# Slot placement of the one-time message-weight products, the order of the normalisation work on the Scalar engine, and the layout of one GpSimd line

A Trainium2 kernel in raw Bass, reviewed for correctness before it was run.

## The reference

~~~python
import numpy as np
import jax
import jax.numpy as jnp
def _softmax(x, axis=-1):
    return jax.nn.softmax(x, axis=axis)
def _gelu(x):
    return jax.nn.gelu(x, approximate=True)
def _silu(x):
    return jax.nn.silu(x)
def _sigmoid(x):
    return jax.nn.sigmoid(x)
def _layernorm(x, axis=-1, eps=1e-05):
    m = jnp.mean(x, axis=axis, keepdims=True)
    v = jnp.var(x, axis=axis, keepdims=True)
    return (x - m) / jnp.sqrt(v + eps)
def _scatter_add(tgt, idx, src, axis=0):
    return tgt.at[idx].add(src)
def _segment_sum(src, seg, n):
    return jax.ops.segment_sum(src, seg, n)
kernel_name = 'mk_adj_resnorm_d2_adj_r2_f43791'
def setup_inputs(seed: int=0):
    np.random.seed(seed)
    _w = jnp.asarray
    def _rec_inputs():
        import jax
        import jax.numpy as jnp
        _gk = jax.random.key(seed)
        x = 7.22e-05 + 1 * jax.random.normal(jax.random.fold_in(_gk, 1), (128, 128, 128), jnp.float32)
        _a = jax.random.bernoulli(jax.random.fold_in(_gk, 2), 0.0625, (128, 128, 128))
        _a = jnp.logical_or(_a, jnp.swapaxes(_a, -1, -2))
        _a = jnp.logical_or(_a, jnp.eye(128, dtype=bool))
        _af = _a.astype(jnp.float32)
        _af = _af * jax.random.uniform(jax.random.fold_in(_gk, 3), (128, 128, 128), jnp.float32, 0.05, 1)
        adj = _af
        _nm = jnp.ones((128, 128), dtype=bool)
        nodemask = jnp.where(_nm, 1.0, 0.0).astype(jnp.float32)
        return (x, adj, nodemask)
    x, adj, nodemask = _rec_inputs()
    def _L0_gnn_setup():
        import jax, jax.numpy as jnp
        import numpy as np
        B, N, F, OUT = (32, 512, 128, 128)
        key = jax.random.key(seed)
        k1, k2, k3, k4, k5 = jax.random.split(key, 5)
        x = jax.random.normal(k1, (B, N, F), dtype=jnp.float32)
        adjacency_matrix = jax.random.uniform(k2, (B, N, N), dtype=jnp.float32)
        alpha = jax.random.uniform(k3, (1,), dtype=jnp.float32)
        W = jax.random.normal(k4, (OUT, F), dtype=jnp.float32) * (1.0 / np.sqrt(F))
        b = jax.random.normal(k5, (OUT,), dtype=jnp.float32) * 0.01
        return {'x': x, 'adjacency_matrix': adjacency_matrix, 'alpha': alpha, 'W': W, 'b': b}
    _L0_gnn_all = _L0_gnn_setup()
    _L0_gnn_in = {k: v for k, v in _L0_gnn_all.items() if k in ('alpha', 'W', 'b')}
    del _L0_gnn_all
    def _L1_gnn_setup():
        import jax, jax.numpy as jnp
        import numpy as np
        B, N, D, C, L = (64, 256, 128, 128, 5)
        EDGE_P = 0.02
        def _gru_cell(m, h, w_ih, w_hh, b_ih, b_hh):
            gi = m @ w_ih.T + b_ih
            gh = h @ w_hh.T + b_hh
            i_r, i_z, i_n = jnp.split(gi, 3, axis=-1)
            h_r, h_z, h_n = jnp.split(gh, 3, axis=-1)
            r = jax.nn.sigmoid(i_r + h_r)
            z = jax.nn.sigmoid(i_z + h_z)
            n = jnp.tanh(i_n + r * h_n)
            return (1.0 - z) * n + z * h
        key = jax.random.key(seed)
        ks = jax.random.split(key, 8)
        x = jax.random.normal(ks[0], (B, N, D), dtype=jnp.float32)
        adj = (jax.random.uniform(ks[1], (B, N, N)) < EDGE_P).astype(jnp.float32)
        mask = jnp.ones((B, N), dtype=jnp.float32)
        s = 1.0 / np.sqrt(C).astype(np.float32)
        weight = jax.random.uniform(ks[2], (L, C, C), minval=-s, maxval=s, dtype=jnp.float32)
        w_ih = jax.random.uniform(ks[3], (3 * C, C), minval=-s, maxval=s, dtype=jnp.float32)
        w_hh = jax.random.uniform(ks[4], (3 * C, C), minval=-s, maxval=s, dtype=jnp.float32)
        b_ih = jax.random.uniform(ks[5], (3 * C,), minval=-s, maxval=s, dtype=jnp.float32)
        b_hh = jax.random.uniform(ks[6], (3 * C,), minval=-s, maxval=s, dtype=jnp.float32)
        return dict(x=x, adj=adj, mask=mask, weight=weight, w_ih=w_ih, w_hh=w_hh, b_ih=b_ih, b_hh=b_hh)
    _L1_gnn_all = _L1_gnn_setup()
    _L1_gnn_in = {k: v for k, v in _L1_gnn_all.items() if k in ('weight', 'w_ih', 'w_hh', 'b_ih', 'b_hh')}
    del _L1_gnn_all
    return {'x': x, 'adj': adj, 'nodemask': nodemask, 'L0_gnn_alpha': _L0_gnn_in['alpha'], 'L0_gnn_W': _L0_gnn_in['W'], 'L0_gnn_b': _L0_gnn_in['b'], 'L1_gnn_weight': _L1_gnn_in['weight'], 'L1_gnn_w_ih': _L1_gnn_in['w_ih'], 'L1_gnn_w_hh': _L1_gnn_in['w_hh'], 'L1_gnn_b_ih': _L1_gnn_in['b_ih'], 'L1_gnn_b_hh': _L1_gnn_in['b_hh']}
def reference(x, adj, nodemask, L0_gnn_alpha, L0_gnn_W, L0_gnn_b, L1_gnn_weight, L1_gnn_w_ih, L1_gnn_w_hh, L1_gnn_b_ih, L1_gnn_b_hh):
    import jax
    import jax.numpy as jnp
    def _L0_gnn_ref(x, adjacency_matrix, alpha, W, b):
        import jax, jax.numpy as jnp
        import numpy as np
        B, N, F, OUT = (32, 512, 128, 128)
        A = adjacency_matrix * alpha[0] + jnp.eye(adjacency_matrix.shape[1], dtype=adjacency_matrix.dtype)
        d = jnp.power(A.sum(axis=2), -0.5)
        norm_A = d[:, :, None] * A * d[:, None, :]
        h = jnp.einsum('bij,bjf->bif', norm_A, x)
        return jax.nn.relu(jnp.einsum('bnf,of->bno', h, W) + b)
    def _L1_gnn_ref(x, adj, mask, weight, w_ih, w_hh, b_ih, b_hh):
        import jax, jax.numpy as jnp
        import numpy as np
        B, N, D, C, L = (64, 256, 128, 128, 5)
        EDGE_P = 0.02
        def _gru_cell(m, h, w_ih, w_hh, b_ih, b_hh):
            gi = m @ w_ih.T + b_ih
            gh = h @ w_hh.T + b_hh
            i_r, i_z, i_n = jnp.split(gi, 3, axis=-1)
            h_r, h_z, h_n = jnp.split(gh, 3, axis=-1)
            r = jax.nn.sigmoid(i_r + h_r)
            z = jax.nn.sigmoid(i_z + h_z)
            n = jnp.tanh(i_n + r * h_n)
            return (1.0 - z) * n + z * h
        A = (adj != 0).astype(x.dtype)
        h = x
        for l in range(weight.shape[0]):
            m = jnp.einsum('bnd,de->bne', h, weight[l])
            agg = jnp.einsum('bij,bid->bjd', A, m)
            h = _gru_cell(agg, h, w_ih, w_hh, b_ih, b_hh)
        return h * mask[..., None]
    x = _layernorm(x + _L0_gnn_ref(x, adj, L0_gnn_alpha, L0_gnn_W, L0_gnn_b), axis=-1)
    x = _layernorm(x + _L1_gnn_ref(x, adj, nodemask, L1_gnn_weight, L1_gnn_w_ih, L1_gnn_w_hh, L1_gnn_b_ih, L1_gnn_b_hh), axis=-1)
    return x
_drawn_inputs = setup_inputs
def setup_inputs(seed=0):
    import zlib
    import numpy as np
    out = dict(_drawn_inputs(seed))
    spreads = {}
    factors = {}
    for name, (base, spread) in spreads.items():
        noise = np.random.default_rng([zlib.crc32(name.encode()), seed]).standard_normal(out[name].shape)
        drawn = base * np.exp(spread * noise) if base else spread * noise
        out[name] = jnp.asarray(drawn.astype(out[name].dtype))
    for name, factor in factors.items():
        out[name] = (out[name] * factor).astype(out[name].dtype)
    return out
~~~

## The kernel before

This version passed the check below.

~~~python
from contextlib import ExitStack
import concourse.bass as bass
from concourse import mybir
P = 128
QUADS = 4
BATCH = 4
COLS = BATCH * P
MESSAGE_SCALE = 1024.0
EPS = 1e-5
F32 = mybir.dt.float32
F32R = mybir.dt.float32r
F16 = mybir.dt.float16
ALU = mybir.AluOpType
ACT = mybir.ActivationFunctionType
AX_X = mybir.AxisListType.X
def resnorm_graph_kernel(nc, x, adj, nodemask, alpha, w0, b0, weight, w_ih, w_hh, b_ih, b_hh, out):
    GRAPHS, NODES, FEATS = x.shape
    LAYERS = weight.shape[0]
    GATES = w_ih.shape[0] // FEATS
    assert NODES == P and FEATS == P and GRAPHS == P and GATES == 3
    NQ = GRAPHS // BATCH
    GROUPS = NQ // QUADS
    STEPS = LAYERS * QUADS
    assert GROUPS * QUADS == NQ and GROUPS % 2 == 0 and LAYERS == 5
    x_v = x.rearrange("(m b) n f -> m n b f", b=BATCH)
    adj_v = adj.rearrange("(m b) i j -> m i b j", b=BATCH)
    out_v = out.rearrange("(m b) n f -> m n b f", b=BATCH)
    with ExitStack() as ctx:
        def sb(name, shape, dt=F32):
            return ctx.enter_context(nc.sbuf_tensor(name, shape, dt))
        def sem(name):
            return ctx.enter_context(nc.semaphore(name))
        ident = sb("ident", [P, P])
        w_ih_in = sb("w_ih_in", [P, GATES, P])
        w_hh_in = sb("w_hh_in", [P, GATES, P])
        weight_in = sb("weight_in", [P, LAYERS, P])
        w0_in = sb("w0_in", [P, P])
        mask_in = sb("mask_in", [P, P])
        bias_in = sb("bias_in", [P, P])
        alpha_col = sb("alpha_col", [P, 1])
        b0_rows = sb("b0_rows", [P, P])
        w_ihT = sb("w_ihT", [P, GATES * P])
        weightT = sb("weightT", [P, LAYERS, P])
        miscT = sb("miscT", [P, 3, P])
        w0T, maskT, biasT = (miscT[:, i, :] for i in range(3))
        w_hh_hi = sb("w_hh_hi", [P, GATES * P], F32R)
        w_hh_lo = sb("w_hh_lo", [P, GATES * P], F32R)
        msg_hi = sb("msg_hi", [P, LAYERS, GATES * P], F32R)
        msg_lo = sb("msg_lo", [P, LAYERS, GATES * P], F32R)
        bias_rz = sb("bias_rz", [P, 2])
        eps_tile = sb("eps_tile", [P, BATCH])
        minus_half = sb("minus_half", [P, BATCH])
        adj_raw = sb("adj_raw", [P, QUADS, COLS])
        x_raw = sb("x_raw", [P, QUADS, COLS])
        deg_sum = sb("deg_sum", [P, BATCH])
        deg = sb("deg", [P, BATCH])
        d_inv = sb("d_inv", [P, QUADS, BATCH])
        xd = sb("xd", [P, 2, COLS])
        normT = sb("normT", [P, 2, COLS])
        convT = sb("convT", [P, COLS])
        y0 = sb("y0", [P, COLS])
        s0 = sb("s0", [P, QUADS, COLS])
        adj01 = sb("adj01", [P, 2, QUADS, COLS], F16)
        x1 = sb("x1", [P, 2, QUADS, COLS])
        stats0 = sb("stats0", [P, BATCH, 6])
        mv0 = sb("mv0", [P, QUADS, BATCH, 2])
        ve0 = sb("ve0", [P, QUADS, BATCH])
        rstd0 = sb("rstd0", [P, QUADS, BATCH])
        shift0 = sb("shift0", [P, QUADS, BATCH])
        h = sb("h", [P, QUADS, COLS])
        h_hi = sb("h_hi", [P, QUADS, COLS], F32R)
        h_lo = sb("h_lo", [P, QUADS, COLS], F32R)
        half = sb("half", [P, 2, 2, COLS], F16)
        nat = sb("nat", [P, 2, 2, COLS], F16)
        agg_hi = sb("agg_hi", [P, 2, COLS], F32R)
        agg_lo = sb("agg_lo", [P, 2, COLS], F32R)
        r_gate = sb("r_gate", [P, COLS])
        z_gate = sb("z_gate", [P, COLS])
        cand = sb("cand", [P, COLS])
        n_gate = sb("n_gate", [P, 2, COLS])
        diff = sb("diff", [P, COLS])
        w = sb("w", [P, QUADS, COLS])
        stats1 = sb("stats1", [P, BATCH, 6])
        mv1 = sb("mv1", [P, QUADS, BATCH, 2])
        ve1 = sb("ve1", [P, QUADS, BATCH])
        rstd1 = sb("rstd1", [P, QUADS, BATCH])
        shift1 = sb("shift1", [P, QUADS, BATCH])
        names = ("ps_t", "ps_agg", "ps_r", "ps_z", "ps_in", "ps_hn", "ps_a", "ps_b")
        ps_t, ps_agg, ps_r, ps_z, ps_in, ps_hn, ps_a, ps_b = (
            ctx.enter_context(nc.psum_tensor(name, [P, COLS], F32)) for name in names)
        bias_zeroed = sem("bias_zeroed")
        consts_set = sem("consts_set")
        ident_set = sem("ident_set")
        first_in = sem("first_in")
        scalars_in = sem("scalars_in")
        weights_in = sem("weights_in")
        misc_turned = sem("misc_turned")
        misc_set = sem("misc_set")
        biases_set = sem("biases_set")
        weights_turned = sem("weights_turned")
        turned_set = sem("turned_set")
        w_hh_hi_set = sem("w_hh_hi_set")
        w_hh_lo_set = sem("w_hh_lo_set")
        msg_mm = sem("msg_mm")
        msg_hi_set = sem("msg_hi_set")
        msg_lo_set = sem("msg_lo_set")
        adj_in = [sem(f"adj_in{q}") for q in range(QUADS)]
        x_in = [sem(f"x_in{q}") for q in range(QUADS)]
        deg_sum_done = sem("deg_sum_done")
        deg_done = sem("deg_done")
        adj01_done = sem("adj01_done")
        d_inv_done = sem("d_inv_done")
        xd_done = sem("xd_done")
        adjT_mm = sem("adjT_mm")
        normT_done = sem("normT_done")
        conv_mm = sem("conv_mm")
        convT_done = sem("convT_done")
        lin_mm = sem("lin_mm")
        y0_done = sem("y0_done")
        s0_done = sem("s0_done")
        mv0_done = sem("mv0_done")
        ve0_done = sem("ve0_done")
        rstd0_done = sem("rstd0_done")
        shift0_done = sem("shift0_done")
        x1_done = sem("x1_done")
        half_hi_done = sem("half_hi_done")
        half_lo_done = sem("half_lo_done")
        turn_asked = sem("turn_asked")
        nat_in = [sem(f"nat_in{i}") for i in range(2)]
        agg_mm = sem("agg_mm")
        agg_hi_done = sem("agg_hi_done")
        agg_lo_done = sem("agg_lo_done")
        r_mm = sem("r_mm")
        hn_mm = sem("hn_mm")
        in_mm = sem("in_mm")
        z_mm = sem("z_mm")
        r_done = sem("r_done")
        z_done = sem("z_done")
        rh_done = sem("rh_done")
        cand_done = sem("cand_done")
        n_done = sem("n_done")
        diff_done = sem("diff_done")
        zdiff_done = sem("zdiff_done")
        h_done = sem("h_done")
        h_hi_done = sem("h_hi_done")
        h_lo_done = sem("h_lo_done")
        first_turn_mm = sem("first_turn_mm")
        h0_done = sem("h0_done")
        nat0_hi_done = sem("nat0_hi_done")
        nat0_lo_done = sem("nat0_lo_done")
        last_turn_mm = sem("last_turn_mm")
        w_done = sem("w_done")
        mv1_done = sem("mv1_done")
        ve1_done = sem("ve1_done")
        rstd1_done = sem("rstd1_done")
        shift1_done = sem("shift1_done")
        out_done = sem("out_done")
        stored = [sem(f"stored{q}") for q in range(QUADS)]
        block = ctx.enter_context(nc.Block())
        def quad_cols(b):
            return slice(b * P, (b + 1) * P)
        def by_graph(ap):
            return ap.rearrange("p (b c) -> p b c", b=BATCH)
        def wait(engine, semaphore, count):
            if not isinstance(count, int) or count > 0:
                engine.wait_ge(semaphore, count)
        def over_groups(engine, group):
            group(-1, 1, False, False, True)
            group(0, 0, False, True, True)
            with engine.Fori(0, (GROUPS - 2) // 2) as i:
                group(2 * i + 1, 1, True, True, True)
                group(2 * i + 2, 0, True, True, True)
            group(GROUPS - 1, 1, True, True, False)
            group(GROUPS, 0, True, False, False)
        def there(s, before, here, after):
            return before if s < 0 else here if s < STEPS else after
        def half_count(g, s):
            s, g = s % STEPS, g + s // STEPS
            return (STEPS - QUADS) * g + s - QUADS + 1
        def nat_count(g, s):
            s, g = s % STEPS, g + s // STEPS
            return 16 * ((STEPS - QUADS) // 2 * g + (s - QUADS) // 2 + 1)
        def quad_at(s, phase, pace):
            k, rest = divmod(s - phase, pace)
            return k if rest == 0 and 0 <= k < QUADS else None
        DEGREE, SCALE, SPREAD, LINEAR, RESIDUAL, STATS, RSTD, NORMED = range(8)
        FIRST_L0 = STEPS - QUADS - NORMED
        TURN_SLOT, MESSAGE_SLOT = FIRST_L0 + 3, FIRST_L0 + 6
        def next_at(s, phase, here):
            return quad_at(s, phase, QUADS) if here else quad_at(s, phase + FIRST_L0, 1)
        LAST_STATS, LAST_RSTD, LAST_NORMED = 2, 3, 4
        def last_at(s, phase, here):
            return quad_at(s, phase, QUADS) if here else quad_at(s, max(0, phase - LAST_RSTD), 1)
        def adjT_bank(here):
            return ps_a if here else ps_in
        MSG_BANKS = (ps_z, ps_t, ps_r, ps_agg, ps_hn)
        def first_group(before, here):
            return not before and here
        def setup_slot(s, slot, before, here):
            return not before and not here and s == slot
        @block.sync
        def _(sp):
            def load(m, k):
                wait(sp, adjT_mm, m - QUADS + 1)
                wait(sp, adj01_done, m - QUADS + 1)
                sp.dma_start(by_graph(adj_raw[:, k, :]), adj_v[m]).then_inc(adj_in[k], 16)
                wait(sp, s0_done, m - QUADS + 1)
                sp.dma_start(by_graph(x_raw[:, k, :]), x_v[m]).then_inc(x_in[k], 16)
            def group(g, par, before, here, after, more):
                for s in range(STEPS):
                    n = STEPS * g + s
                    s2 = s + 2
                    if s2 % STEPS >= QUADS and there(s2, before, here, after):
                        wait(sp, half_lo_done, half_count(g, s2))
                        sp.sem_inc(turn_asked, 1)
                        sp.dma_start_transpose(
                            nat[:, s2 % 2, :, :].rearrange("p t (b f) -> p (t b) f", f=P),
                            half[:, s2 % 2, :, :].rearrange("p t c -> p (t c)")).then_inc(nat_in[s2 % 2], 16)
                    k = last_at(s, LAST_NORMED + 1, here)
                    if before and k is not None:
                        m = QUADS * (g - 1) + k
                        wait(sp, out_done, m + 1)
                        sp.dma_start(out_v[m], by_graph(w[:, k, :])).then_inc(stored[k], 16)
                    k = next_at(s, RESIDUAL + 1, here)
                    if more and k is not None:
                        load(QUADS * (g + 2) + k, k)
            for k in range(QUADS):
                load(k, k)
            group(-1, 1, False, False, True, True)
            group(0, 0, False, True, True, True)
            with sp.Fori(0, (GROUPS - 4) // 2) as i:
                group(2 * i + 1, 1, True, True, True, True)
                group(2 * i + 2, 0, True, True, True, True)
            for g in range(GROUPS - 3, GROUPS + 1):
                group(g, g % 2, True, g < GROUPS, g < GROUPS - 1, g < GROUPS - 2)
            for q in range(QUADS):
                sp.wait_ge(stored[q], 16 * GROUPS)
        @block.tensor
        def _(pe):
            pe.wait_ge(ident_set, 2)
            pe.wait_ge(first_in, 16 * 4)
            for i, a in enumerate((w0_in, mask_in, bias_in)):
                last = nc.tensor.transpose(ps_z[:, quad_cols(i)], a[:], ident[:])
            last.then_inc(misc_turned, 1)
            def turn_weights():
                pe.wait_ge(weights_in, 16 * 3)
                turns = [(ps_r, g, w_ih_in[:, g, :]) for g in range(GATES)]
                turns += [(ps_hn, g, w_hh_in[:, g, :]) for g in range(GATES)]
                turns += [(ps_hn, GATES, weight_in[:, LAYERS - 1, :])]
                turns += [(ps_agg, l, weight_in[:, l, :]) for l in range(LAYERS - 1)]
                for bank, i, a in turns:
                    last = nc.tensor.transpose(bank[:, quad_cols(i)], a, ident[:])
                last.then_inc(weights_turned, 1)
            def message_weights():
                pe.wait_ge(misc_set, 1)
                pe.wait_ge(turned_set, 3)
                pe.wait_ge(w_hh_lo_set, 1)
                for l, bank in enumerate(MSG_BANKS):
                    nc.tensor.matmul(bank[:, 0:GATES * P], weightT[:, l, :], w_ihT[:], start=True, stop=True)\
                        .then_inc(msg_mm, 1)
            def product(bank, weights, moving, start, stop):
                (w_hi, w_lo), (m_hi, m_lo) = weights, moving
                nc.tensor.matmul(bank[:], w_lo, m_hi, start=start, stop=False)
                nc.tensor.matmul(bank[:], w_hi, m_lo, start=False, stop=False)
                return nc.tensor.matmul(bank[:], w_hi, m_hi, start=False, stop=stop)
            def group(g, par, before, here, after):
                for s in range(STEPS):
                    n = STEPS * g + s
                    q, l = s % QUADS, s // QUADS
                    s1, s2 = s + 1, s + 2
                    state = (h_hi[:, q, :], h_lo[:, q, :])
                    msgs = (agg_hi[:, s % 2, :], agg_lo[:, s % 2, :])
                    def w_state(gate):
                        return w_hh_hi[:, quad_cols(gate)], w_hh_lo[:, quad_cols(gate)]
                    def w_msgs(gate):
                        return msg_hi[:, l, quad_cols(gate)], msg_lo[:, l, quad_cols(gate)]
                    if setup_slot(s, TURN_SLOT, before, here):
                        turn_weights()
                    if setup_slot(s, MESSAGE_SLOT, before, here):
                        message_weights()
                    if here:
                        if first_group(before, here) and s == 0:
                            pe.wait_ge(msg_lo_set, LAYERS)
                        wait(pe, h_hi_done, n + 1)
                        wait(pe, h_lo_done, n + 1)
                        wait(pe, r_done, n)
                        product(ps_r, w_state(0), state, True, False)
                        wait(pe, agg_hi_done, n + 1)
                        wait(pe, agg_lo_done, n + 1)
                        product(ps_r, w_msgs(0), msgs, False, True).then_inc(r_mm, 1)
                    if here:
                        wait(pe, rh_done, n)
                        product(ps_hn, w_state(2), state, True, True).then_inc(hn_mm, 1)
                    if there(s1, before, here, after):
                        if s1 % STEPS < QUADS:
                            wait(pe, nat0_hi_done, QUADS * (g + s1 // STEPS) + s1 % STEPS + 1)
                            wait(pe, nat0_lo_done, QUADS * (g + s1 // STEPS) + s1 % STEPS + 1)
                        else:
                            pe.wait_ge(nat_in[s1 % 2], nat_count(g, s1))
                        wait(pe, adj01_done, QUADS * (g + s1 // STEPS) + s1 % QUADS + 1)
                        wait(pe, agg_lo_done, n + 1)
                        for b in range(BATCH):
                            edges = adj01[:, (par + s1 // STEPS) % 2, s1 % QUADS, quad_cols(b)]
                            nc.tensor.matmul(ps_agg[:, quad_cols(b)], nat[:, s1 % 2, 1, quad_cols(b)], edges,
                                             start=True, stop=False)
                            last = nc.tensor.matmul(ps_agg[:, quad_cols(b)], nat[:, s1 % 2, 0, quad_cols(b)], edges,
                                                    start=False, stop=True)
                        last.then_inc(agg_mm, 1)
                    q2, l2 = s2 % QUADS, s2 % STEPS // QUADS
                    g2 = g + s2 // STEPS
                    if l2 == 0 and (before if s2 < STEPS else here):
                        wait(pe, h_done, n + 2 - QUADS + 1)
                        wait(pe, w_done, QUADS * (g2 - 1) + q2)
                        wait(pe, convT_done, QUADS * (g2 + 1) if there(s2, before, here, after) else NQ)
                        for b in range(BATCH):
                            last = nc.tensor.transpose(ps_b[:, quad_cols(b)], h[:, q2, quad_cols(b)], ident[:])
                        last.then_inc(last_turn_mm, 1)
                    if l2 == 0 and there(s2, before, here, after):
                        m = QUADS * g2 + q2
                        wait(pe, x1_done, m + 1)
                        wait(pe, h0_done, m)
                        for b in range(BATCH):
                            last = nc.tensor.transpose(ps_t[:, quad_cols(b)],
                                                       x1[:, (par + s2 // STEPS) % 2, q2, quad_cols(b)], ident[:])
                        last.then_inc(first_turn_mm, 1)
                    k = next_at(s, LINEAR, here)
                    if after and k is not None:
                        m = QUADS * (g + 1) + k
                        wait(pe, xd_done, m + 1)
                        wait(pe, normT_done, m + 1)
                        wait(pe, convT_done, m)
                        if before:
                            wait(pe, w_done, QUADS * g)
                        for b in range(BATCH):
                            last = nc.tensor.matmul(ps_b[:, quad_cols(b)], xd[:, k % 2, quad_cols(b)],
                                                    normT[:, k % 2, quad_cols(b)], start=True, stop=True)
                        last.then_inc(conv_mm, 1)
                    if here:
                        wait(pe, cand_done, n)
                        product(ps_in, w_msgs(2), msgs, True, True).then_inc(in_mm, 1)
                    k = next_at(s, SCALE, here)
                    if after and k is not None:
                        m = QUADS * (g + 1) + k
                        pe.wait_ge(adj_in[k], 16 * (g + 2))
                        wait(pe, y0_done if here else normT_done, m)
                        for b in range(BATCH):
                            last = nc.tensor.transpose(adjT_bank(here)[:, quad_cols(b)], adj_raw[:, k, quad_cols(b)],
                                                       ident[:])
                        last.then_inc(adjT_mm, 1)
                    if here:
                        wait(pe, z_done, n)
                        product(ps_z, w_state(1), state, True, False)
                        product(ps_z, w_msgs(1), msgs, False, True).then_inc(z_mm, 1)
                    k = next_at(s, LINEAR, here)
                    if after and k is not None:
                        wait(pe, convT_done, QUADS * (g + 1) + k + 1)
                        wait(pe, y0_done, QUADS * (g + 1) + k)
                        if first_group(before, True) and k == 0:
                            pe.wait_ge(misc_set, 1)
                        for b in range(BATCH):
                            last = nc.tensor.matmul(ps_a[:, quad_cols(b)], convT[:, quad_cols(b)], w0T,
                                                    start=True, stop=True)
                        last.then_inc(lin_mm, 1)
            over_groups(pe, group)
        @block.scalar
        def _(act):
            act.dma_start(w0_in[:], w0).then_inc(first_in, 16)
            act.dma_start(mask_in[:], nodemask).then_inc(first_in, 16)
            act.wait_ge(bias_zeroed, 1)
            act.dma_start(bias_in[0:GATES, :], b_ih.rearrange("(g c) -> g c", g=GATES)).then_inc(first_in, 16)
            act.dma_start(bias_in[GATES:2 * GATES, :], b_hh.rearrange("(g c) -> g c", g=GATES)).then_inc(first_in, 16)
            act.dma_start(w_ih_in[:], w_ih.rearrange("(g c) e -> c g e", g=GATES)).then_inc(weights_in, 16)
            act.dma_start(weight_in[:], weight.rearrange("l d e -> d l e")).then_inc(weights_in, 16)
            act.dma_start(w_hh_in[:], w_hh.rearrange("(g c) e -> c g e", g=GATES)).then_inc(weights_in, 16)
            def turn_weights():
                act.wait_ge(weights_turned, 1)
                nc.scalar.activation(w_ihT[:], ps_r[:, 0:GATES * P], ACT.Copy).then_inc(turned_set, 1)
                nc.scalar.activation(w_hh_hi[:], ps_hn[:, 0:GATES * P], ACT.Copy).then_inc(w_hh_hi_set, 1)
                nc.scalar.activation(weightT[:, 0:LAYERS - 1, :].rearrange("p l d -> p (l d)"), ps_agg[:],
                                     ACT.Copy).then_inc(turned_set, 1)
                act.wait_ge(w_hh_lo_set, 1)
                nc.scalar.activation(weightT[:, LAYERS - 1, :], ps_hn[:, GATES * P:], ACT.Copy)\
                    .then_inc(turned_set, 1)
            def message_weights():
                for l, bank in enumerate(MSG_BANKS):
                    act.wait_ge(msg_mm, l + 1)
                    nc.scalar.activation(msg_hi[:, l, :], bank[:, 0:GATES * P], ACT.Copy,
                                         scale=1.0 / MESSAGE_SCALE).then_inc(msg_hi_set, 1)
            def group(g, par, before, here, after):
                for s in range(STEPS):
                    n = STEPS * g + s
                    s2, s1 = s + 2, s + 1
                    q2, l2 = s2 % QUADS, s2 % STEPS // QUADS
                    par2 = (par + s2 // STEPS) % 2
                    k0 = next_at(s, NORMED, here) if after else None
                    k1 = last_at(s, LAST_NORMED, here) if before else None
                    def normed(graphs):
                        last0 = last1 = None
                        for b in graphs:
                            if k0 is not None:
                                wait(act, shift0_done, QUADS * (g + 1) + k0 + 1)
                                last0 = nc.scalar.activation(
                                    x1[:, 1 - par, k0, quad_cols(b)], s0[:, k0, quad_cols(b)], ACT.Identity,
                                    bias=shift0[:, k0, b:b + 1], scale=rstd0[:, k0, b:b + 1])
                            if k1 is not None:
                                wait(act, shift1_done, QUADS * (g - 1) + k1 + 1)
                                last1 = nc.scalar.activation(
                                    w[:, k1, quad_cols(b)], w[:, k1, quad_cols(b)], ACT.Identity,
                                    bias=shift1[:, k1, b:b + 1], scale=rstd1[:, k1, b:b + 1])
                        return last0, last1
                    if setup_slot(s, TURN_SLOT, before, here):
                        turn_weights()
                    if setup_slot(s, MESSAGE_SLOT, before, here):
                        message_weights()
                    if first_group(before, here) and s == 0:
                        act.wait_ge(biases_set, 1)
                    if l2 > 0 and there(s2, before, here, after):
                        wait(act, h_done, n + 2 - QUADS + 1)
                        if s >= QUADS:
                            act.wait_ge(nat_in[s % 2], nat_count(g, s))
                        nc.scalar.activation(half[:, s2 % 2, 0, :], h[:, q2, :], ACT.Copy,
                                             scale=MESSAGE_SCALE).then_inc(half_hi_done, 1)
                    if there(s - 1, before, here, after):
                        wait(act, z_mm, n)
                        wait(act, zdiff_done, n - 1)
                        nc.scalar.activation(z_gate[:], ps_z[:], ACT.Sigmoid, bias=bias_rz[:, 1:2]).then_inc(z_done, 1)
                    if here:
                        wait(act, r_mm, n + 1)
                        wait(act, rh_done, n)
                        nc.scalar.activation(r_gate[:], ps_r[:], ACT.Sigmoid, bias=bias_rz[:, 0:1]).then_inc(r_done, 1)
                    if there(s1, before, here, after):
                        wait(act, agg_mm, n + 2)
                        wait(act, z_mm, n)
                        nc.scalar.activation(agg_hi[:, s1 % 2, :], ps_agg[:], ACT.Copy).then_inc(agg_hi_done, 1)
                    k = next_at(s, LINEAR, here)
                    if after and k is not None:
                        m = QUADS * (g + 1) + k
                        wait(act, conv_mm, m + 1)
                        wait(act, lin_mm, m)
                        nc.scalar.activation(convT[:], ps_b[:], ACT.Copy).then_inc(convT_done, 1)
                    normed(range(BATCH // 2))
                    if l2 == 0 and there(s2, before, here, after):
                        m = QUADS * (g + s2 // STEPS) + q2
                        wait(act, agg_mm, n + 1)
                        wait(act, x1_done, m + 1)
                        nc.scalar.activation(nat[:, s2 % 2, 0, :], x1[:, par2, q2, :], ACT.Copy,
                                             scale=MESSAGE_SCALE).then_inc(nat0_hi_done, 1)
                        wait(act, first_turn_mm, m + 1)
                        wait(act, h_done, n + 2 - QUADS + 1)
                        nc.scalar.activation(h[:, q2, :], ps_t[:], ACT.Copy).then_inc(h0_done, 1)
                    if there(s2, before, here, after):
                        if l2 == 0:
                            wait(act, h0_done, QUADS * (g + s2 // STEPS) + q2 + 1)
                        else:
                            wait(act, h_done, n + 2 - QUADS + 1)
                        nc.scalar.activation(h_hi[:, q2, :], h[:, q2, :], ACT.Copy).then_inc(h_hi_done, 1)
                    if here:
                        wait(act, cand_done, n + 1)
                        wait(act, h_done, n - 1)
                        nc.scalar.activation(n_gate[:, s % 2, :], cand[:], ACT.Tanh,
                                             bias=biasT[:, 2:3]).then_inc(n_done, 1)
                    last0, last1 = normed(range(BATCH // 2, BATCH))
                    if k0 is not None:
                        last0.then_inc(x1_done, 1)
                    if k1 is not None:
                        last1.then_inc(out_done, 1)
            over_groups(act, group)
        @block.vector
        def _(dve):
            dve.wait_ge(misc_turned, 1)
            nc.vector.tensor_copy(miscT[:].rearrange("p i c -> p (i c)"), ps_z[:, 0:3 * P]).then_inc(misc_set, 1)
            dve.wait_ge(misc_set, 1)
            nc.vector.tensor_tensor(bias_rz[:], biasT[:, 0:2], biasT[:, GATES:GATES + 2], ALU.add)\
                .then_inc(biases_set, 1)
            dve.wait_ge(scalars_in, 16 * 2)
            def turn_weights():
                dve.wait_ge(w_hh_hi_set, 1)
                nc.vector.tensor_tensor(w_hh_lo[:], ps_hn[:, 0:GATES * P], w_hh_hi[:].bitcast(F32), ALU.subtract)\
                    .then_inc(w_hh_lo_set, 1)
            def message_weights():
                for l, bank in enumerate(MSG_BANKS):
                    dve.wait_ge(msg_hi_set, l + 1)
                    nc.vector.scalar_tensor_tensor(msg_lo[:, l, :], bank[:, 0:GATES * P], 1.0 / MESSAGE_SCALE,
                                                   msg_hi[:, l, :].bitcast(F32), ALU.mult, ALU.subtract)\
                        .then_inc(msg_lo_set, 1)
            def norm_stats(src, stats):
                for b in range(BATCH):
                    nc.vector.bn_stats(stats[:, b, :], src[:, quad_cols(b)])
            def norm_aggregate(stats, mv, mv_sem):
                dve.drain()
                for b in range(BATCH):
                    last = nc.vector.bn_aggr(mv[:, b, :], stats[:, b, :])
                last.then_inc(mv_sem, 1)
            def group(g, par, before, here, after):
                for s in range(STEPS):
                    n = STEPS * g + s
                    s2, s1 = s + 2, s + 1
                    q2, l2 = s2 % QUADS, s2 % STEPS // QUADS
                    g2 = g + s2 // STEPS
                    par2 = (par + s2 // STEPS) % 2
                    def next_quad(phase):
                        return next_at(s, phase, here) if after else None
                    def into_s0(k):
                        m = QUADS * (g + 1) + k
                        wait(dve, y0_done, m + 1)
                        dve.wait_ge(x_in[k], 16 * (g + 2))
                        wait(dve, x1_done, m - QUADS + 1)
                        nc.vector.scalar_tensor_tensor(s0[:, k, :], y0[:], 0.0, x_raw[:, k, :], ALU.max, ALU.add)\
                            .then_inc(s0_done, 1)
                    def residual(k):
                        m = QUADS * (g + 1) + k
                        wait(dve, s0_done, m)
                        wait(dve, lin_mm, m + 1)
                        for b in range(BATCH):
                            last = nc.vector.scalar_tensor_tensor(y0[:, quad_cols(b)], ps_a[:, quad_cols(b)],
                                                                  d_inv[:, k, b:b + 1], b0_rows[:], ALU.mult, ALU.add)
                        last.then_inc(y0_done, 1)
                        if not here:
                            into_s0(k)
                    def scale(k):
                        m = QUADS * (g + 1) + k
                        wait(dve, adjT_mm, m + 1)
                        wait(dve, conv_mm, m - 1)
                        nc.vector.scalar_tensor_tensor(
                            by_graph(normT[:, k % 2, :]), by_graph(adjT_bank(here)[:]), alpha_col[:],
                            ident[:].unsqueeze(1).to_broadcast([P, BATCH, P]), ALU.mult, ALU.add)\
                            .then_inc(normT_done, 1)
                    def statistics(k):
                        wait(dve, s0_done, QUADS * (g + 1) + k + 1)
                        wait(dve, mv0_done, QUADS * (g + 1) + k)
                        norm_stats(s0[:, k, :], stats0)
                        if not here:
                            norm_aggregate(stats0, mv0[:, k, :, :], mv0_done)
                    def degree(k):
                        m = QUADS * (g + 1) + k
                        dve.wait_ge(adj_in[k], 16 * (g + 2))
                        wait(dve, deg_done, m)
                        nc.vector.reduce_sum(deg_sum[:], by_graph(adj_raw[:, k, :]), axis=AX_X)\
                            .then_inc(deg_sum_done, 1)
                        wait(dve, d_inv_done, m)
                        wait(dve, deg_sum_done, m + 1)
                        nc.vector.tensor_scalar(deg[:], deg_sum[:], alpha_col[:], 1.0, ALU.mult, ALU.add)\
                            .then_inc(deg_done, 1)
                    def pattern(k):
                        wait(dve, agg_mm, STEPS * g)
                        nc.vector.tensor_scalar(adj01[:, 1 - par, k, :], adj_raw[:, k, :], 0.0, None,
                                                ALU.not_equal).then_inc(adj01_done, 1)
                    def last_statistics():
                        k = last_at(s, LAST_STATS, here)
                        if before and k is not None:
                            if k > 0:
                                dve.wait_ge(mv1_done, QUADS * (g - 1) + k)
                            norm_stats(w[:, k, :], stats1)
                            norm_aggregate(stats1, mv1[:, k, :, :], mv1_done)
                    if setup_slot(s, TURN_SLOT, before, here):
                        turn_weights()
                    if setup_slot(s, MESSAGE_SLOT, before, here):
                        message_weights()
                    if not here:
                        last_statistics()
                    k = next_at(s, NORMED, here)
                    if after and k is not None:
                        wait(dve, rstd0_done, QUADS * (g + 1) + k + 1)
                        nc.vector.scalar_tensor_tensor(shift0[:, k, :], mv0[:, k, :, 0], -1.0,
                                                       rstd0[:, k, :], ALU.mult, ALU.mult)\
                            .then_inc(shift0_done, 1)
                    k = last_at(s, LAST_NORMED, here)
                    if before and k is not None:
                        wait(dve, rstd1_done, QUADS * (g - 1) + k + 1)
                        nc.vector.scalar_tensor_tensor(shift1[:, k, :], mv1[:, k, :, 0], -1.0,
                                                       rstd1[:, k, :], ALU.mult, ALU.mult)\
                            .then_inc(shift1_done, 1)
                    if l2 > 0 and there(s2, before, here, after):
                        wait(dve, half_hi_done, half_count(g, s2))
                        nc.vector.scalar_tensor_tensor(half[:, s2 % 2, 1, :], h[:, q2, :], MESSAGE_SCALE,
                                                       half[:, s2 % 2, 0, :], ALU.mult, ALU.subtract)\
                            .then_inc(half_lo_done, 1)
                    if after and here:
                        if next_quad(RESIDUAL + 1) is not None:
                            into_s0(next_quad(RESIDUAL + 1))
                        if next_quad(STATS + 1) is not None:
                            norm_aggregate(stats0, mv0[:, next_quad(STATS + 1), :, :], mv0_done)
                    if here:
                        wait(dve, hn_mm, n + 1)
                        wait(dve, r_done, n + 1)
                        wait(dve, n_done, n)
                        nc.vector.scalar_tensor_tensor(cand[:], ps_hn[:], biasT[:, 5:6], r_gate[:], ALU.add, ALU.mult)\
                            .then_inc(rh_done, 1)
                    if there(s1, before, here, after):
                        wait(dve, agg_hi_done, n + 2)
                        nc.vector.tensor_tensor(agg_lo[:, s1 % 2, :], ps_agg[:], agg_hi[:, s1 % 2, :].bitcast(F32),
                                                ALU.subtract).then_inc(agg_lo_done, 1)
                    if here:
                        wait(dve, rh_done, n + 1)
                        wait(dve, in_mm, n + 1)
                        nc.vector.tensor_tensor(cand[:], ps_in[:], cand[:], ALU.add).then_inc(cand_done, 1)
                    if there(s - 1, before, here, after):
                        wait(dve, zdiff_done, n)
                        nc.vector.tensor_tensor(h[:, (s - 1) % QUADS, :], n_gate[:, (s - 1) % 2, :], diff[:],
                                                ALU.add).then_inc(h_done, 1)
                    if l2 == 0 and there(s2, before, here, after):
                        wait(dve, nat0_hi_done, QUADS * g2 + q2 + 1)
                        nc.vector.scalar_tensor_tensor(nat[:, s2 % 2, 1, :], x1[:, par2, q2, :], MESSAGE_SCALE,
                                                       nat[:, s2 % 2, 0, :], ALU.mult, ALU.subtract)\
                            .then_inc(nat0_lo_done, 1)
                    if l2 == 0 and (before if s2 < STEPS else here):
                        m = QUADS * (g2 - 1) + q2
                        wait(dve, last_turn_mm, m + 1)
                        if before and s2 >= STEPS:
                            for q in [0] if q2 == 0 else range(1, QUADS):
                                dve.wait_ge(stored[q], 16 * g)
                        for b in range(BATCH):
                            last = nc.vector.scalar_tensor_tensor(
                                w[:, q2, quad_cols(b)], ps_b[:, quad_cols(b)], maskT[:, bass.ds(BATCH * m + b, 1)],
                                x1[:, 1 - par2, q2, quad_cols(b)], ALU.mult, ALU.add)
                        last.then_inc(w_done, 1)
                    if next_quad(RESIDUAL) is not None:
                        residual(next_quad(RESIDUAL))
                    if next_quad(SCALE) is not None:
                        scale(next_quad(SCALE))
                    if next_quad(STATS) is not None:
                        statistics(next_quad(STATS))
                    if next_quad(DEGREE) is not None:
                        degree(next_quad(DEGREE))
                    if next_quad(LINEAR) is not None:
                        pattern(next_quad(LINEAR))
                    if here:
                        last_statistics()
            over_groups(dve, group)
        @block.gpsimd
        def _(pool):
            nc.gpsimd.memset(bias_in[:], 0.0).then_inc(bias_zeroed, 1)
            nc.gpsimd.memset(ident[:], 0.0).then_inc(ident_set, 1)
            pool.wait_ge(ident_set, 1)
            nc.gpsimd.affine_select(out=ident[:], in_=ident[:], compare_op=ALU.not_equal, fill=1.0, base=0,
                                    pattern=[[-1, P]], channel_multiplier=1).then_inc(ident_set, 1)
            pool.dma_start(alpha_col[:], alpha.rearrange("(a n) -> a n", a=1).to_broadcast([P, 1]))\
                .then_inc(scalars_in, 16)
            pool.dma_start(b0_rows[:], b0.rearrange("(a n) -> a n", a=1).to_broadcast([P, P])).then_inc(scalars_in, 16)
            nc.gpsimd.memset(eps_tile[:], EPS).then_inc(consts_set, 1)
            nc.gpsimd.memset(minus_half[:], -0.5).then_inc(consts_set, 1)
            pool.wait_ge(consts_set, 2)
            def norm_scale(mv, mv_sem, ve, ve_sem, rstd, rstd_sem, m, k):
                wait(pool, mv_sem, m + 1)
                nc.gpsimd.tensor_tensor(ve[:, k, :], mv[:, k, :, 1], eps_tile[:], ALU.add)\
                    .then_inc(ve_sem, 1)
                wait(pool, ve_sem, m + 1)
                nc.gpsimd.tensor_tensor(rstd[:, k, :], ve[:, k, :], minus_half[:], ALU.pow)\
                    .then_inc(rstd_sem, 1)
            def group(g, par, before, here, after):
                for s in range(STEPS):
                    n = STEPS * g + s
                    s1 = s + 1
                    if there(s1, before, here, after):
                        wait(pool, h_hi_done, n + 2)
                        nc.gpsimd.tensor_tensor(h_lo[:, s1 % QUADS, :], h[:, s1 % QUADS, :], h_hi[:, s1 % QUADS, :].bitcast(F32),
                                                ALU.subtract).then_inc(h_lo_done, 1)
                    if there(s - 1, before, here, after):
                        wait(pool, n_done, n)
                        wait(pool, h_done, n - 1)
                        nc.gpsimd.tensor_tensor(diff[:], h[:, (s - 1) % QUADS, :], n_gate[:, (s - 1) % 2, :],
                                                ALU.subtract).then_inc(diff_done, 1)
                    if there(s - 1, before, here, after):
                        wait(pool, diff_done, n)
                        wait(pool, z_done, n)
                        nc.gpsimd.tensor_tensor(diff[:], diff[:], z_gate[:], ALU.mult).then_inc(zdiff_done, 1)
                    k = next_at(s, SPREAD, here)
                    if after and k is not None:
                        m = QUADS * (g + 1) + k
                        wait(pool, d_inv_done, m + 1)
                        pool.wait_ge(x_in[k], 16 * (g + 2))
                        wait(pool, conv_mm, m - 1)
                        nc.gpsimd.tensor_tensor(by_graph(xd[:, k % 2, :]), by_graph(x_raw[:, k, :]),
                                                d_inv[:, k, :].unsqueeze(2).to_broadcast([P, BATCH, P]),
                                                ALU.mult).then_inc(xd_done, 1)
                    k = next_at(s, SCALE, here)
                    if after and k is not None:
                        m = QUADS * (g + 1) + k
                        wait(pool, deg_done, m + 1)
                        wait(pool, y0_done, m - QUADS + 1)
                        nc.gpsimd.tensor_tensor(d_inv[:, k, :], deg[:], minus_half[:], ALU.pow).then_inc(d_inv_done, 1)
                    k = next_at(s, RSTD, here)
                    if after and k is not None:
                        m = QUADS * (g + 1) + k
                        wait(pool, x1_done, m - QUADS + 1)
                        norm_scale(mv0, mv0_done, ve0, ve0_done, rstd0, rstd0_done, m, k)
                    k = last_at(s, LAST_RSTD, here)
                    if before and k is not None:
                        m = QUADS * (g - 1) + k
                        norm_scale(mv1, mv1_done, ve1, ve1_done, rstd1, rstd1_done, m, k)
            over_groups(pool, group)
_INS = ["x", "adj", "nodemask", "L0_gnn_alpha", "L0_gnn_W", "L0_gnn_b", "L1_gnn_weight", "L1_gnn_w_ih",
        "L1_gnn_w_hh", "L1_gnn_b_ih", "L1_gnn_b_hh"]
def kernel(**inputs):
    import numpy as _np
    import concourse.bacc as _bacc
    from concourse import mybir as _mybir
    from concourse.bass_utils import run_bass_kernel_spmd as _run
    nc = _bacc.Bacc("TRN2", target_bir_lowering=False, num_devices=1)
    arrays, args = {}, []
    for name in _INS:
        a = _np.ascontiguousarray(inputs[name])
        arrays[f"in_{name}_dram"] = a
        args.append(nc.dram_tensor(f"in_{name}_dram", a.shape, _mybir.dt.from_np(a.dtype), kind="ExternalInput").ap())
    shape = inputs["x"].shape
    args.append(nc.dram_tensor("out_dram", shape, _mybir.dt.float32, kind="ExternalOutput").ap())
    resnorm_graph_kernel(nc, *args)
    r = _run(nc, [arrays], core_ids=[0])
    return r.results[0]["out_dram"]
~~~

## The change

The change tunes the schedule of a hand-synchronised graph network kernel. The one-time products that fold `weight` into `w_ih` move two slots later in the prologue, to `FIRST_L0 + 8`, where the tensor engine has no convolution work left. In every slot the first half of the normalisation is issued after the `nat`, `h` and `h_hi` copies, so the copies that feed the recurrence leave the Scalar engine sooner. The arithmetic is meant to stay the same.

~~~diff
--- before.py
+++ after.py
@@ -184,9 +184,9 @@
             k, rest = divmod(s - phase, pace)
             return k if rest == 0 and 0 <= k < QUADS else None
         DEGREE, SCALE, SPREAD, LINEAR, RESIDUAL, STATS, RSTD, NORMED = range(8)
         FIRST_L0 = STEPS - QUADS - NORMED
-        TURN_SLOT, MESSAGE_SLOT = FIRST_L0 + 3, FIRST_L0 + 6
+        TURN_SLOT, MESSAGE_SLOT = FIRST_L0 + 3, FIRST_L0 + 8
         def next_at(s, phase, here):
             return quad_at(s, phase, QUADS) if here else quad_at(s, phase + FIRST_L0, 1)
         LAST_STATS, LAST_RSTD, LAST_NORMED = 2, 3, 4
         def last_at(s, phase, here):
@@ -437,9 +437,8 @@
                         m = QUADS * (g + 1) + k
                         wait(act, conv_mm, m + 1)
                         wait(act, lin_mm, m)
                         nc.scalar.activation(convT[:], ps_b[:], ACT.Copy).then_inc(convT_done, 1)
-                    normed(range(BATCH // 2))
                     if l2 == 0 and there(s2, before, here, after):
                         m = QUADS * (g + s2 // STEPS) + q2
                         wait(act, agg_mm, n + 1)
                         wait(act, x1_done, m + 1)
@@ -453,8 +452,9 @@
                             wait(act, h0_done, QUADS * (g + s2 // STEPS) + q2 + 1)
                         else:
                             wait(act, h_done, n + 2 - QUADS + 1)
                         nc.scalar.activation(h_hi[:, q2, :], h[:, q2, :], ACT.Copy).then_inc(h_hi_done, 1)
+                    normed(range(BATCH // 2))
                     if here:
                         wait(act, cand_done, n + 1)
                         wait(act, h_done, n - 1)
                         nc.scalar.activation(n_gate[:, s % 2, :], cand[:], ACT.Tanh,
@@ -652,10 +652,10 @@
                     n = STEPS * g + s
                     s1 = s + 1
                     if there(s1, before, here, after):
                         wait(pool, h_hi_done, n + 2)
-                        nc.gpsimd.tensor_tensor(h_lo[:, s1 % QUADS, :], h[:, s1 % QUADS, :], h_hi[:, s1 % QUADS, :].bitcast(F32),
-                                                ALU.subtract).then_inc(h_lo_done, 1)
+                        nc.gpsimd.tensor_tensor(h_lo[:, s1 % QUADS, :], h[:, s1 % QUADS, :],
+                                                h_hi[:, s1 % QUADS, :].bitcast(F32), ALU.subtract).then_inc(h_lo_done, 1)
                     if there(s - 1, before, here, after):
                         wait(pool, n_done, n)
                         wait(pool, h_done, n - 1)
                         nc.gpsimd.tensor_tensor(diff[:], h[:, (s - 1) % QUADS, :], n_gate[:, (s - 1) % 2, :],
~~~

## The check

The check is the build for the chip, then a run in the instruction-level simulator with its race detector on. The run must end, and the outputs must be finite and agree with the reference within bounds. The ways it can end:

A. it passes
B. a data race: two accesses to the same memory (SBUF, PSUM or DRAM) that nothing orders, a PSUM bank conflict among them
C. a semaphore race: a wait that different increments can meet, or an increment or clear that is not ordered with a wait and can change what the wait sees
D. deadlock or hang: instructions wait on each other for ever, whether the build finds the cycle, the simulator stops, or the run times out
E. NaN or inf turns up in an output or on the way
F. wrong values: finite, but they differ from the reference by more than the check allows
G. a read of memory that was never written or still holds another tile's data, or an access out of bounds
H. the build refuses the kernel: no space, an operand or instruction that the hardware rules do not allow, or a check of the builder such as low-precision accumulation
I. the chip stops the program with an error

## The review, before the run

**Numbers.** STEPS = 20, QUADS = 4, GROUPS = 8 and FIRST_L0 = 9. TURN_SLOT stays 12. MESSAGE_SLOT goes from 15 to 17. `setup_slot` is true only in group -1, where the phases fall on these slots:
- SCALE on 10..13
- LINEAR on 12..15
- RESIDUAL on 13..16
- STATS on 14..17
- NORMED on 16..19

**The moved `normed` half.** `x1_done` and `out_done` are still raised at the end of the slot, after the second half. The waits on `shift0_done` and `shift1_done` move with the code. The `nat` copy in slots 18 and 19 needs `x1` from slots 16 and 17 in the prologue, or from 7 and 11 in steady state. All of these are earlier slots. The `s0`, `w`, `rstd` and `shift` buffers are still released by the same end-of-slot increments. No new cycle or race follows.

**GpSimd line.** Only the line break changed.

**Deadlock at slot 17.** PE needs `turned_set` 3 and `w_hh_lo_set` 1, both from slot 12. Its last earlier work is the slot 15 `lin_mm`, which needs `y0_done` 3 from DVE slot 15. ACT then needs `msg_mm`, and DVE needs `msg_hi_set`. The chain closes without a loop.

**Reuse of the message banks** `(ps_z, ps_t, ps_r, ps_agg, ps_hn)`. `message_weights` on PE waits for nothing after its five matmuls. ACT then reads each bank into `msg_hi`, and DVE reads it into `msg_lo`. The next PE write to each bank must follow both reads.
- `ps_r`, `ps_z`, `ps_hn`: next written in group 0, slot 0 or later, after `pe.wait_ge(msg_lo_set, LAYERS)`. Safe.
- `ps_agg`: next written in slot 19, after `nat0_hi_done` 1 and `nat0_lo_done` 1. ACT and DVE raise these in slot 18, after their slot 17 reads. Safe.
- `ps_t`: next written in slot 18 by the first-turn transposes (s2 = 20, q2 = 0, m = 0). The guards are `wait(pe, x1_done, m + 1)`, which is 1, and `wait(pe, h0_done, m)`, which is 0 and is not emitted. `msg_lo_set` is not awaited until group 0.

**The `ps_t` guard, worked out.** `x1_done` reaches 1 at the end of ACT slot 16.
- With the message work in slot 15, this was enough. ACT had already read `ps_t`. Its `x1` waited for `shift0_done` 1, which DVE raises in slot 16 after its slot 15 `msg_lo`. The bank was released through this chain without being named.
- With the work in slot 17, `x1_done` = 1 and `shift0_done` = 1 both come before the ACT and DVE reads. Nothing in PE slots 17 or 18 waits for `msg_hi_set`, `msg_lo_set` or a second `x1_done`.
- So the transposes into `ps_t` are unordered against the `msg_hi[:, 1, :]` activation and the `msg_lo[:, 1, :]` subtraction.
- `x1_done` 2 would give the order, but it follows message work that itself needs the fifth `msg_mm`. It cannot already be there when PE reaches its wait just after that matmul.

PE reaches slot 17 soon after `lin_mm` 4. At that time DVE still has slot 15 and 16 statistics and the last residual to do, so a real overlap is plausible. The Trainium skill's PSUM page says that TensorE writing a bank and quadrant while another engine reads it is a collision, not an arbitrated access. Even without overlap in time, a race detector has no happens-before edge to find.

**Numerics, shapes, dtypes.** Unchanged. An early overwrite would spoil layer 1's message weights, but the race report should come first.

**Least trusted place:** `wait(pe, x1_done, m + 1)` before the `ps_t` transposes at slot 18 of group -1. A cure would be a wait there for `msg_lo_set` at 2 or more, or the old slot.

Chances: A 6, B 88, C 1, D 1, E 0.5, F 2, G 0.5, H 0.5, I 0.5.

Forecast: B

## The result

The version failed with a data race.

~~~text
PsumBankConflict: PSUM bank conflict (core 0): PE WRITE(ps_t) and the earlier Activation READ(ps_t) both use PSUM bank 0, partitions 0-31, and nothing orders them: the earlier instruction is Activation instruction #21 and engine PE is only synchronized with Activation instructions through #19. Two engines may not access one 2048-byte PSUM bank within the same 32-partition quadrant at the same time, reads included and whether or not their bytes overlap (here partitions 0-127 on Activation and 0-127 on PE): the bank is one single-ported RAM per partition and the hardware does not arbitrate. On trn2 the NEFF runs to completion and NRT reports TRAINIUM_NC_ERROR_TYPE_PSUM_COLLISION (NRT_EXEC_COMPLETED_WITH_ERR, code 1004), a colliding read can return corrupted data and a colliding Activation or DVE write is mostly dropped; measured for every pairing of a PE write, an Activation read or write and a DVE read or write in one block, clean across quadrants and across banks. Order the two with a semaphore wait, or put them on different banks. (neuron-cc's scheduler fences such pairs, in a pass concourse does not run; Tile serializes the accesses to each PSUM bank.)
Prior Instruction I-4466 : ACT Activation wait:S[msg_mm]>=2 out=[dt.float32r@msg_hi_set+384:[[1920, 128], [1, 384]]] in=[dt.float32@ps_t_set:[[512, 128], [1, 384]], 0, 0.0009765625, 0] func=ActivationFunctionType.Copy  update:S[msg_hi_set]++1
Current Instruction I-799 :  PE Matmult wait:S[x1_done]>=1 out=[dt.float32@ps_t_set:[[512, 128], [1, 128]]] in=[dt.float32@ident_set:[[128, 128], [1, 128]], dt.float32@x1_set:[[4096, 128], [1, 128]]] start_tensor_calc=True stop_tensor_calc=True is_transpose=True tile_size=(128, 128) tile_position=(0, 0) 
~~~

## The repair

A later version passed the same check. Against the failing version:

~~~diff
--- before.py
+++ after.py
@@ -279,8 +279,6 @@
                     if setup_slot(s, MESSAGE_SLOT, before, here):
                         message_weights()
                     if here:
-                        if first_group(before, here) and s == 0:
-                            pe.wait_ge(msg_lo_set, LAYERS)
                         wait(pe, h_hi_done, n + 1)
                         wait(pe, h_lo_done, n + 1)
                         wait(pe, r_done, n)
@@ -319,6 +317,8 @@
                         m = QUADS * g2 + q2
                         wait(pe, x1_done, m + 1)
                         wait(pe, h0_done, m)
+                        if setup_slot(s, STEPS - 2, before, here):
+                            pe.wait_ge(msg_lo_set, LAYERS)
                         for b in range(BATCH):
                             last = nc.tensor.transpose(ps_t[:, quad_cols(b)],
                                                        x1[:, (par + s2 // STEPS) % 2, q2, quad_cols(b)], ident[:])
@@ -654,7 +654,8 @@
                     if there(s1, before, here, after):
                         wait(pool, h_hi_done, n + 2)
                         nc.gpsimd.tensor_tensor(h_lo[:, s1 % QUADS, :], h[:, s1 % QUADS, :],
-                                                h_hi[:, s1 % QUADS, :].bitcast(F32), ALU.subtract).then_inc(h_lo_done, 1)
+                                                h_hi[:, s1 % QUADS, :].bitcast(F32), ALU.subtract)\
+                            .then_inc(h_lo_done, 1)
                     if there(s - 1, before, here, after):
                         wait(pool, n_done, n)
                         wait(pool, h_done, n - 1)
~~~

## Which parts matter

Each of these was run through the same check:

- only the part of the repair at lines 282 to 283 (from `if first_group(before, here) and s == 0:`) of the failing version: failed with a data race, as before
- only the part of the repair at lines 322 to 322 (from `for b in range(BATCH):`) of the failing version: passed the check
- only the part of the repair at lines 657 to 657 (from `h_hi[:, s1 % QUADS, :].bitcast(F32), ALU.subtract).then_inc(h_lo_done,`) of the failing version: failed with a data race, as before

## Why

**The lines.** With STEPS 20 and `NORMED` 7, `FIRST_L0 = STEPS - QUADS - NORMED` is 9. The line `TURN_SLOT, MESSAGE_SLOT = FIRST_L0 + 3, FIRST_L0 + 8` therefore puts the message products in slot 17 of group -1. They were in slot 15 before. `MSG_BANKS = (ps_z, ps_t, ps_r, ps_agg, ps_hn)` gives `ps_t` to layer 1.

PE issues five matmuls there and waits for no reader. ACT copies each bank into `msg_hi`, and DVE then reads the same bank for `msg_lo`.

**The next writer of `ps_t`.** In slot 18, s2 is 20, so PE turns `x1` for m = 0 into `ps_t`. Its guards are `wait(pe, x1_done, m + 1)`, which is 1, and `wait(pe, h0_done, m)`, which is 0 and is not emitted. PE's only direct wait on the message readers, `pe.wait_ge(msg_lo_set, LAYERS)`, stands in group 0, slot 0.

**Why it held before.** The last ACT instruction of slot 16 raises `x1_done` to 1.
- With the products in slot 15, ACT had already issued its `ps_t` read before that instruction.
- That `x1` work also waited for `shift0_done` 1, which DVE raises in slot 16, after its slot 15 reads.

A wait on `x1_done` thus covered both readers without naming them. From slot 17 the readers come after that increment, and the wait covers neither.

**The message, counted.** ACT issues, in order:
- 7 DMA starts
- 4 copies in `turn_weights` (slot 12)
- 4 `convT` copies (slots 12 to 15)
- 4 `x1` activations (slot 16)

That makes 19, and number 19 carries `x1_done` 1. In slot 17, #20 reads `ps_z` and #21 reads `ps_t`. This agrees with "Activation instruction #21" against "synchronized with Activation instructions through #19". The printed waits, `S[msg_mm]>=2` and `S[x1_done]>=1`, name the same pair. By the code DVE's `msg_lo` read of `ps_t` is equally unordered, although the report names only the ACT read.

**The repair.** The added lines `if setup_slot(s, STEPS - 2, before, here):` and `pe.wait_ge(msg_lo_set, LAYERS)` stand before the slot 18 transposes. The run with only this part passed.

It is a cure. Five `msg_lo_set` increments mean that all five DVE reads are done, and each waited for `msg_hi_set` of its own layer, so the ACT reads are done too. No loop arises: the five matmuls precede the wait in PE order, and the slot 17 work on ACT and DVE needs nothing from PE's slot 18.

Removing the wait from group 0, slot 0 is not a cure. Alone, it failed as before. With the new wait it is harmless, because PE has already waited for the same count in slot 18. Rewrapping the GpSimd line changes no instruction, and alone it failed as before.

**Other parts of the change.** No run separates the moved `normed(range(BATCH // 2))` from the moved slot. By the code it is not involved, since `x1_done` is still raised by the second half at the end of the slot. `FIRST_L0 + 7` would place the products in slot 16 ahead of the `x1` work and should keep the old chain (not run). A wait for `msg_lo_set` 2 should suffice for `ps_t` (not run).

## On a chip

Yes, it can do harm whenever the accesses overlap: the skill's PSUM page says a TensorE write beside a ScalarE or VectorE read of one bank and quadrant raises `PSUM_COLLISION`, and that colliding reads return wrong data. By the code, a transpose that lands before a read would also put turned `x1` data into layer 1's `msg_hi` or `msg_lo`. No chip run is shown, so how often the two overlap there is open.

## The review in hindsight

The review was right in letter, bank and wait. The step that decided it was to list the next PE write to each of the five message banks and evaluate its guards: "The guards are `wait(pe, x1_done, m + 1)`, which is 1, and `wait(pe, h0_done, m)`, which is 0 and is not emitted".

It then compared where `x1_done` 1 stands in ACT order for slot 15 and for slot 17. That showed that the old order was carried by a semaphore that names neither `ps_t` nor the message weights. Closing `ps_agg` through `nat0_hi_done` and `nat0_lo_done`, and the other three banks through `msg_lo_set`, left `ps_t` as the only open place. One of the two cures it proposed, a `msg_lo_set` wait at that point, is the kind of wait that the repair adds.

## What to carry to other kernels

When one-time work moves to a later slot, list every PSUM bank it borrows, find the next access to each by an engine other than its reader in the new order, and put numbers into that access's waits. A bank may have been released only through a semaphore raised for something else; such cover ends once the readers come after that increment. Put a wait that covers every reader before the first reuse, not only before a later use of the result, and remember that a wait for count 0 is no wait.
